# A change to a kernel

A Trainium2 kernel in raw Bass. Each change is traced through the code before it is run; then its result is given, and at the end why.

## The inputs

From the reference program:

~~~python
kernel_name = 'mk_gnn_ffn_d1_gnn_r8_3f4dca'
~~~

The reference program's inputs, by name, type and shape:

~~~text
x: float32 [6250, 256]
src: int32 [100000]
dst: int32 [100000]
L0_gnn_W: float32 [4, 256, 64]
L0_gnn_attn: float32 [4, 128]
L0_gnn_W_out: float32 [256, 256]
L0_ffn_router_w: float32 [8, 256]
L0_ffn_w1: float32 [8, 256, 256]
L0_ffn_b1: float32 [8, 256]
L0_ffn_w2: float32 [8, 256, 256]
L0_ffn_b2: float32 [8, 256]
~~~

## The kernel

This version passes the check below. Parts that the changes do not touch are left out, as marked.

~~~python
from contextlib import ExitStack
import concourse.bass as bass
from concourse import mybir
F32 = mybir.dt.float32
F32R = mybir.dt.float32r
BF16 = mybir.dt.bfloat16
I32 = mybir.dt.int32
U32 = mybir.dt.uint32
ALU = mybir.AluOpType
ACT = mybir.ActivationFunctionType
AX = mybir.AxisListType.X
ENG = mybir.EngineType
P = 128
BIG = 1.0e30
EPS = 1e-5
Q = 125
BT = 16
def gnn_ffn_kernel(nc, x, src, dst, W, attn, W_out, rw, w1, b1, w2, b2, out):
    N, D = x.shape
    E = src.shape[0]
    H, _, DH = W.shape
    NE = rw.shape[0]
    KC = D // P
    HW = DH + 1
    ROW = H * HW
    WIDE = ROW + H
    NB = N // Q
    CH = 800
    NCH = E // CH
    assert NB * Q == N and NCH * CH == E and NCH <= P and NB <= P
    TILES = (E + (P - 1) * NB) // P
    NBAT = -(-max(TILES, (E + P * NB) // P) // BT)
    NTS = NBAT * BT
    G = -(-(NTS + 1) // P)
    GT = G * P
    QUADS = BT // 4
    RING = 3
    AB = 3
    ZW = BT * H
    OHQ = 4
    GB = 3
    GROUPS = -(-NB // GB)
    size = lambda g: min(GB, NB - g * GB)
    parts = lambda g: [range(0, 2)] + ([range(2, 3)] if size(g) == 3 else [])
    START = 8
    PER = 3 * BT
    most = (E + P * NB) // P
    def tiles_of(g):
        nb = min(NB, (g + 1) * GB)
        return NTS if nb == NB else most * nb // NB
    def internal(name, shape, dt=F32):
        return nc.dram_tensor(name, shape, dt, kind="Internal").ap()
# ... lines 53 to 59 left out
    with ExitStack() as ctx:
        def sb(name, shape, dt=F32):
            return ctx.enter_context(nc.sbuf_tensor(name, shape, dt))
# ... lines 63 to 81 left out
        with ExitStack() as st:
            def s1(name, shape, dt=F32):
                return st.enter_context(nc.sbuf_tensor(name, shape, dt))
            def sem(name):
                return st.enter_context(nc.semaphore("p_" + name))
            bank = [st.enter_context(nc.psum_tensor(f"bank{i}", [P, 512], F32)) for i in range(8)]
# ... lines 88 to 94 left out
            CB_ = 10
            NCK = NB // CB_
# ... lines 97 to 155 left out
            SPLIT = 112
            def load_x(eng, c):
                b0 = c * CB_
                eng.dma_start(xall[0:SPLIT, b0:b0 + CB_, :], xv[0:SPLIT, b0:b0 + CB_, :]).then_inc(ld_x[c], 16)
                eng.dma_start(xall[SPLIT:Q, b0:b0 + CB_, :], xv[SPLIT:Q, b0:b0 + CB_, :]).then_inc(ld_x[c], 16)
            RELAT, SRCAT, VALAT = 36, 39, 42
            with nc.Block() as block:
# ... lines 163 to 176 left out
                    def store(m):
                        sp.wait_ge(prc, 2 * m + 2)
                        v = 2 * (m % 2)
                        for lo, hi in ((0, SPLIT), (SPLIT, Q)):
                            sp.dma_start(tv[lo:hi, 2 * m:2 * m + 2, :], hrow[lo:hi, v:v + 2, :]).then_inc(row_st[m % 2], 16)
# ... lines 182 to 228 left out
                    def normal(c):
                        pool.wait_ge(rs_ok, c + 1)
                        for b in range(c * CB_, (c + 1) * CB_):
                            gp.tensor_scalar(xall[0:Q, b, :], xall[0:Q, b, :], mv[0:Q, b, 0:1], rstd[0:Q, b:b + 1],
                                             ALU.subtract, ALU.mult).then_inc(xn_ok, 1)
# ... lines 234 to 251 left out
                    def link(ins):
                        n_dv[0] += 1
                        ins.then_inc(dv, 1)
                        dve.wait_ge(dv, n_dv[0])
# ... lines 256 to 301 left out
                    def norm(c):
                        dve.wait_ge(sd_out, c + 1)
                        b0, b1_ = c * CB_, (c + 1) * CB_
                        v.reciprocal(rstd[0:Q, b0:b1_], sd[0:Q, b0:b1_]).then_inc(rs_ok, 1)
# ... lines 306 to 404 left out
                    def two_banks(a, o_lo, o_hi, wait, n, done):
                        dve.wait_ge(wait, n)
                        v.tensor_copy(o_lo, a[0]).then_inc(done, 1)
                        v.tensor_copy(o_hi, a[1]).then_inc(done, 1)
# ... lines 409 to 433 left out
                def _(pe):
                    T = nc.tensor
# ... lines 436 to 439 left out
                    def turn(b):
                        pe.wait_ge(xn_ok, b + 1)
                        if b >= 2:
                            pe.wait_ge(trc, b - 1)
                        for k in range(KC):
                            t = T.transpose(bank[b % 2][:, k * Q:(k + 1) * Q], xall[0:Q, b, k * P:(k + 1) * P], ident[0:Q, 0:Q])
                        t.then_inc(tr, 1)
                    def product(b):
                        pe.wait_ge(trc, b + 1)
                        if b >= 3:
                            pe.wait_ge(prc, b - 2)
                            pe.wait_ge(dN_ok, b - 2)
                        for k in range(KC):
                            m = T.matmul(bank[2 + b % 3][0:Q, 0:WIDE], xnT[:, b % 2, k, :], wcat[:, k, :], start=k == 0, stop=k == KC - 1)
                        m.then_inc(pr, 1)
                    def turns(a, n, done):
                        for g in range(G):
                            t = T.transpose(bank[6 + g // 4][0:n, g % 4 * P:(g % 4 + 1) * P], a[:, g, :], ident[:])
                        t.then_inc(done, 1)
# ... lines 459 to 481 left out
                def _(act):
                    A = nc.scalar
# ... lines 484 to 490 left out
                    def root(c):
                        b0, b1_ = c * CB_, (c + 1) * CB_
                        act.wait_ge(sd_in, (c + 1) * CB_)
                        A.activation(sd[0:Q, b0:b1_], mv[0:Q, b0:b1_, 1], ACT.Sqrt, bias=eps_sb[0:Q, 0:1]).then_inc(sd_out, 1)
                    def copy_t(b):
                        act.wait_ge(tr, b + 1)
                        if b >= 2:
                            act.wait_ge(pr, b - 1)
                        A.copy(xnT[:, b % 2].rearrange("p k n -> p (k n)"), bank[b % 2][:, 0:KC * Q]).then_inc(trc, 1)
                    def copy_h(b):
                        act.wait_ge(pr, b + 1)
                        m = b // 2
                        if m >= 2:
                            act.wait_ge(row_st[m % 2], 32 * (m // 2))
                        A.copy(hrow[0:Q, b % 4, :], bank[2 + b % 3][0:Q, 0:ROW]).then_inc(prc, 1)
                        A.copy(dN[0:Q, b, :], bank[2 + b % 3][0:Q, ROW:WIDE]).then_inc(dN_ok, 1)
# ... lines 507 to 514 left out
        with ExitStack() as st:
            def s2(name, shape, dt=F32):
                return st.enter_context(nc.sbuf_tensor(name, shape, dt))
            def sem(name):
                return st.enter_context(nc.semaphore("e_" + name))
            agg_ps = st.enter_context(nc.psum_tensor("agg_ps", [P, AB, 512], F32))
            aggf = agg_ps[:, :, :].rearrange("p b c -> p (b c)")
            kbank, hb0, hb1, ob0, ob1 = (st.enter_context(nc.psum_tensor(n, [P, 512], F32))
# ... lines 523 to 530 left out
            iota_ps = kbank[:, 320:320 + P]
            sc_ps = kbank[:, 480:480 + H]
            ring = s2("ring", [P, RING * BT, ROW])
            ring4 = ring[:, :, :].rearrange("p k (h w) -> p k h w", h=H)
            oh = s2("oh", [P, OHQ, 4, P])
            OT = s2("OT", [P, BT * P], BF16)
            flags = s2("flags", [ZW, 2, P + 1])
            masks = s2("masks", [H, 2, 4, BT + 1])
            tabs = s2("tabs", [1, 3, 5, BT], I32)
            dsum, eC, arg = (s2(n, [P, ZW]) for n in ("dsum", "eC", "arg"))
            FR = s2("FR", [ZW, 2 * P])
            Xm = s2("Xm", [ZW, 2, BT])
            EX = s2("EX", [H, 2, 2, BT + 1])
            CC = s2("CC", [H, 2, BT])
            tt_ = s2("tt_", [H, 1])
            DG = s2("DG", [H, H])
            ohF = s2("ohF", [H, P])
            CB = s2("CB", [ZW, 2])
            rho = s2("rho", [ZW, P])
            f2, r2 = FR[:, 0:P], FR[:, P:2 * P]
            scA = s2("scA", [P, H])
            sc = s2("sc", [P, H])
            y = s2("y", [P, 2, GB, D])
            xn = s2("xn", [P, GB, D])
            oT = s2("oT", [P, 2, KC, Q])
            cT = oT[0:NE, :, :, :].rearrange("p b k c -> p (b k c)")[:, 0:GB * Q]
            EVEN = GB * Q + GB * Q % 2
            xTh = s2("xTh", [P, 2, KC, EVEN], F32R)
            xTl = s2("xTl", [P, 2, KC, EVEN], F32R)
            hT = s2("hT", [P, 2, KC, GB * Q])
            den = s2("den", [P, GB, H])
            rden = s2("rden", [P, GB, H])
            stat = s2("stat4", [P, GB, 6])
            mv = s2("mv4", [P, GB, 2])
            sd = s2("sd4", [P, GB])
            rstd = s2("rstd4", [P, GB])
            lg = s2("lg", [P, GB, NE])
            top = s2("top", [P, GB, 8])
            topi = s2("topi", [P, GB, 8], U32)
            topf = s2("topf", [P, GB, 2])
            ex = s2("ex", [P, GB, NE + 2])
            dif = s2("dif", [P, GB, NE + 2])
            sm, rsm, psm, rps = (s2(n, [P, GB]) for n in ("sm", "rsm", "psm", "rps"))
            pr = s2("pr4", [P, GB, 2])
            wt = s2("wt", [P, GB, 2])
            cmb = s2("cmb", [P, 2, GB, NE])
            cmb2 = s2("cmb2", [P, GB, NE])
            S = {n: sem(n) for n in (
                "lk init am zr otc D e eT x1m X CC CBp rho rT arg sc al oh msg rs agg ev "
                "on tt oc pj x1 va sq xk tu uh ul rt lgc dif exr cm ct cc yb yd yi h1 gl y2 ya st tops").split()}
            fld = [sem(f"fld{r}") for r in range(RING)]
            gathered = [sem(f"gathered{r}") for r in range(RING)]
            x_ld = [sem(f"x_ld{u}") for u in range(2)]
            y_st = [sem(f"y_st{u}") for u in range(2)]
            WHY = "worked out on the chip from a block number that is at most NB - 1"
            def loads(eng, ap, top_):
                return nc.values_load_multi_w_load_instructions(ap, engines=[eng], min_val=0, max_val=top_,
                                                                skip_runtime_bounds_check_because=WHY)[1]
            FETCHED = 16 * 4
            fetched = lambda b: FETCHED * (b // RING + 1)
            HC = lambda g, e, f: 2 * NE * g + 2 * e + f + 1
            YC = lambda g, e, i: NE * GB * g + size(g) * e + i + 1
            TC = lambda g, part: 2 * g + part + 1
            NC_ = lambda g: GB * g + size(g)
            bytes_of = lambda g: 16 * (GB * (g // 2) + size(g))
            LAST = START + 3 * GROUPS
            def place(it):
                return ((it - START) // 3, (it - START) % 3 * BT) if it >= START - 3 else (None, 0)
            with nc.Block() as block:
                @block.sync
                def _(sp):
                    def fetch(b):
                        t0 = b * BT
                        r = b % RING
                        if b >= 1:
                            sp.wait_ge(S["D"], b)
                        if b >= 2:
                            sp.wait_ge(S["rho"], b - 1)
                        if b >= 3:
                            sp.wait_ge(S["agg"], BT * (b - 2))
                            sp.wait_ge(S["ev"], BT * (b - 2) - 1)
                            if b > 3:
                                sp.wait_ge(S["rs"], b - 3)
                        sp.dma_start(OT[:, :], relb_d[t0:t0 + BT, :].rearrange("t e -> (t e)").partition_broadcast(P)).then_inc(fld[r], 16)
                        sp.dma_start(flags[:, b % 2, :], flag_d[t0:t0 + BT, :].unsqueeze(1).to_broadcast([BT, H, P + 1])).then_inc(fld[r], 16)
                        sp.dma_start(masks[:, b % 2], mask_d[:, t0:t0 + BT + 1].partition_broadcast(H)).then_inc(fld[r], 16)
                        sp.dma_start(tabs[0:1, b % 3], tab_d[:, t0:t0 + BT].unsqueeze(0)).then_inc(fld[r], 16)
                    def load_x(g):
                        u = g % 2
                        if g >= 2:
                            sp.wait_ge(y_st[u], bytes_of(g - 2))
                        rows_ = loads(ENG.SP, rotI[0:1, g, :], (NB - 1) * Q)
                        for i in range(size(g)):
                            sp.dma_start(y[0:Q, u, i, :], x[bass.ds(rows_[i], Q), :]).then_inc(x_ld[u], 16)
                    def store_y(g):
                        u = g % 2
                        sp.wait_ge(S["ya"], YC(g, NE - 1, size(g) - 1))
                        rows_ = loads(ENG.SP, rotI[0:1, g, :], (NB - 1) * Q)
                        for i in range(size(g)):
                            sp.dma_start(out[bass.ds(rows_[i], Q), :], y[0:Q, u, i, :]).then_inc(y_st[u], 16)
                    fetch(0)
                    for it in range(-1, LAST):
                        if it + 2 < NBAT:
                            fetch(it + 2)
                        p, s = place(it)
                        if p is not None and s == 0:
                            if p >= 1:
                                store_y(p - 1)
                            if p + 1 < GROUPS:
                                load_x(p + 1)
                    store_y(GROUPS - 1)
                    for u in range(2):
                        sp.wait_ge(y_st[u], bytes_of(GROUPS - 1 if (GROUPS - 1) % 2 == u else GROUPS - 2))
                @block.gpsimd
                def _(pool):
                    for b in range(NBAT):
                        for k in range(BT):
                            if b >= RING and k % 4 == 0:
                                pool.wait_ge(S["agg"], BT * (b - RING) + k + 4)
                            t = b * BT + k
                            pool.indirect_dma_start(out=ring[:, b % RING * BT + k, :], out_offset=None, in_=table[:, :],
                                                    in_offset=bass.IndirectOffsetOnAxis(ap=srcE[:, t:t + 1], axis=0)).then_inc(gathered[b % RING], 16)
                @block.vector
                def _(dve):
                    v = nc.vector
                    n_lk = [0]
                    def link(ins):
                        n_lk[0] += 1
                        ins.then_inc(S["lk"], 1)
                        dve.wait_ge(S["lk"], n_lk[0])
                    def pair_(one, two):
                        n_lk[0] += 2
                        one.then_inc(S["lk"], 1)
                        two.then_inc(S["lk"], 1)
                        dve.wait_ge(S["lk"], n_lk[0])
                    def transposed_onehot(b):
                        dve.wait_ge(fld[b % RING], fetched(b))
                        v.tensor_scalar(OT[:, :], OT[:, :], pid[:, 0:1], None, ALU.is_equal).then_inc(S["otc"], 1)
                    def onehot(b, q):
                        free = BT * b + 4 * q - 4 * OHQ + 4
                        if free > 0:
                            dve.wait_ge(S["agg"], free)
                        t0 = b * BT + 4 * q
                        v.tensor_tensor(oh[:, (4 * b + q) % OHQ], iota_ps.unsqueeze(1).to_broadcast([P, 4, P]),
                                        relE[:, t0:t0 + 4].unsqueeze(2).to_broadcast([P, 4, P]), ALU.is_equal).then_inc(S["oh"], 1)
                    def front(b):
                        k0 = b % RING * BT
                        dve.wait_ge(S["D"], b + 1)
                        link(v.tensor_reduce(dsum[:, :], D_ps.rearrange("p (c s) -> p c s", s=3), AX, ALU.add))
                        dve.wait_ge(gathered[b % RING], 16 * BT * (b // RING + 1))
                        zv = dsum[:, :].rearrange("p (k h) -> p k h", h=H)
                        link(v.tensor_tensor(zv, ring4[:, k0:k0 + BT, :, DH], zv, ALU.add))
                        v.scalar_tensor_tensor(eC[:, :], dsum[:, :], 0.2, dsum[:, :], ALU.mult, ALU.max).then_inc(S["e"], 1)
                    def inside(b):
                        kf, kr = flags[:, b % 2, 0:P], flags[:, b % 2, 1:P + 1]
                        dve.wait_ge(S["eT"], b + 1)
                        pair_(v.tensor_tensor_scan(FR[:, 0:P], kf, eT_ps, -BIG, ALU.add, ALU.max),
                              v.tensor_tensor_scan(FR[:, 2 * P - 1:P - 1:-1], kr[:, ::-1], eT_ps[:, ::-1], -BIG, ALU.add, ALU.max))
                        v.tensor_tensor(Xm[:, :, :], FR[:, P - 1:P + 1].unsqueeze(2).to_broadcast([ZW, 2, BT]), kmask[:, :, :],
                                        ALU.mult).then_inc(S["x1m"], 1)
                    def across(b):
                        m, cur = masks[:, b % 2], EX[:, b % 2]
                        a, ga, gb = m[:, 0, :], m[:, 1, :], m[:, 2, :]
                        dve.wait_ge(S["X"], b + 1)
                        pair_(v.tensor_tensor_scan(cur[:, 0, 1:BT + 1], ga[:, 0:BT], X_ps[:, 0, :], cur[:, 0, 0:1], ALU.add, ALU.max),
                              v.tensor_tensor_scan(cur[:, 1, BT - 1::-1], gb[:, BT - 1::-1], X_ps[:, 1, ::-1], -BIG, ALU.add, ALU.max))
                        link(v.scalar_tensor_tensor(tt_[:, :], cur[:, 0, 0:1], cur[:, 1, 0:1], a[:, 0:1], ALU.subtract, ALU.subtract))
                        pair_(v.tensor_tensor(CC[:, 0, :], cur[:, 0, 0:BT], a[:, 0:BT], ALU.add),
                              v.tensor_tensor(CC[:, 1, :], cur[:, 1, 1:BT + 1], a[:, 1:BT + 1], ALU.add))
                        pair_(v.tensor_copy(EX[:, (b + 1) % 2, 0, 0:1], cur[:, 0, BT:BT + 1]),
                              v.tensor_scalar(DG[:, :], ident[0:H, 0:H], tt_[:, 0:1], 0.0, ALU.mult, ALU.min))
                        v.tensor_scalar(ohF[:, :], iotaR[0:H, :], m[:, 3, 0:1], None, ALU.is_equal).then_inc(S["CC"], 1)
                    def whole(b):
                        kf, kr = flags[:, b % 2, 0:P], flags[:, b % 2, 1:P + 1]
                        dve.wait_ge(S["CBp"], b + 1)
                        pair_(v.tensor_tensor(Xm[:, :, :], C_ps, kmask[:, :, :], ALU.mult),
                              v.tensor_copy(scA[:, :], sc_ps))
                        link(v.tensor_reduce(CB[:, :], Xm[:, :, :], AX, ALU.add))
                        pair_(v.tensor_tensor_scan(f2[:, :], kf, eT_ps, CB[:, 0:1], ALU.add, ALU.max),
                              v.tensor_tensor_scan(r2[:, ::-1], kr[:, ::-1], eT_ps[:, ::-1], CB[:, 1:2], ALU.add, ALU.max))
                        v.tensor_tensor(rho[:, :], f2[:, :], r2[:, :], ALU.max).then_inc(S["rho"], 1)
                    def argument(b):
                        dve.wait_ge(S["rT"], b + 1)
                        v.tensor_tensor(arg[:, :], eC[:, :], rT_ps, ALU.subtract).then_inc(S["arg"], 1)
                    def rescale(b):
                        pb = loads(ENG.DVE, tabs[0:1, b % 3, 0, 0:4], (AB - 1) * 512)
                        dve.wait_ge(S["sc"], b + 1)
                        dve.wait_ge(S["agg"], BT * b)
                        dve.wait_ge(S["zr"], BT * b)
                        a = aggf[:, bass.ds(pb[0], ROW)].rearrange("p (h w) -> p h w", h=H)
                        v.tensor_tensor(a, a, sc[:, :].unsqueeze(2).to_broadcast([P, H, HW]), ALU.mult).then_inc(S["rs"], 1)
                    def message(b, q):
                        k0 = b % RING * BT + 4 * q
                        if q == 0:
                            dve.wait_ge(S["al"], 2 * (b + 1))
                        m = ring4[:, k0:k0 + 4, :, 0:DH]
                        al = alpha_ps[:, 4 * H * q:4 * H * (q + 1)].rearrange("p (k h) -> p k h", h=H).unsqueeze(3)
                        v.tensor_tensor(m, m, al.to_broadcast([P, 4, H, DH]), ALU.mult).then_inc(S["msg"], 1)
                    def edges(it, k):
                        b = it + 1
                        if k == 2 and 0 <= it < NBAT:
                            if b < NBAT:
                                dve.wait_ge(S["D"], b + 1)
                            onehot(it, 3)
                        if b >= NBAT:
                            return
                        if k in (4, 8, 15):
                            onehot(b, {4: 0, 8: 1, 15: 2}[k])
                        if k == 15 and b >= 1:
                            rescale(b)
                        if k == 2:
                            front(b)
                        elif k == 3:
                            inside(b)
                        elif k == 5:
                            across(b)
                        elif k == 7:
                            whole(b)
                        elif k == 9:
                            argument(b)
                        elif k == 10 and b + 1 < NBAT:
                            transposed_onehot(b + 1)
                        elif 11 <= k <= 14:
                            message(b, k - 11)
                    acc4 = acc[:, :, :].rearrange("p b (h w) -> p b h w", h=H)
                    def divide(g):
                        n, j0 = size(g), g * GB
                        dve.wait_ge(S["ev"], tiles_of(g))
                        link(v.tensor_scalar(den[0:Q, 0:n, :], acc4[0:Q, j0:j0 + n, :, DH], 1e-8, None, ALU.add))
                        link(v.reciprocal(rden[0:Q, 0:n, :], den[0:Q, 0:n, :]))
                        if g > 0:
                            dve.wait_ge(S["tu"], TC(g - 1, 1))
                        v.tensor_tensor(xn[0:Q, 0:n, :].rearrange("p b (h w) -> p b h w", h=H), acc4[0:Q, j0:j0 + n, :, 0:DH],
                                        rden[0:Q, 0:n, :].unsqueeze(3).to_broadcast([Q, n, H, DH]), ALU.mult).then_inc(S["on"], 1)
                    def residual(g, part):
                        u, blocks = g % 2, parts(g)[part]
                        i0, n = blocks[0], len(blocks)
                        dve.wait_ge(x_ld[u], bytes_of(g))
                        dve.wait_ge(S["pj"], TC(g, part))
                        yb_ = y[0:Q, u, i0:i0 + n, :]
                        v.tensor_tensor(yb_, yb_, ob1[0:Q, 0:n * D].rearrange("p (b d) -> p b d", d=D), ALU.add).then_inc(S["x1"], 1)
                        dve.wait_ge(S["x1"], TC(g, part))
                        for i in blocks:
                            link(v.bn_stats(stat[0:Q, i, :], y[0:Q, u, i, :]))
                    def variance(g):
                        n = size(g)
                        m_, v_, s_ = mv[0:Q, 0:n, 0], mv[0:Q, 0:n, 1], stat[0:Q, 0:n, :]
                        pair_(v.tensor_tensor(m_, s_[:, :, 1], s_[:, :, 4], ALU.add),
                              v.tensor_tensor(v_, s_[:, :, 1], s_[:, :, 4], ALU.subtract))
                        pair_(v.tensor_scalar(m_, m_, 0.5, None, ALU.mult),
                              v.tensor_tensor(v_, v_, v_, ALU.mult))
                        pair_(v.tensor_tensor(s_[:, :, 2], s_[:, :, 2], s_[:, :, 5], ALU.add),
                              v.tensor_scalar(v_, v_, 0.25, None, ALU.mult))
                        v.scalar_tensor_tensor(v_, s_[:, :, 2], 1.0 / D, v_, ALU.mult, ALU.add).then_inc(S["va"], 1)
                    def norm(g):
                        u, n = g % 2, size(g)
                        dve.wait_ge(S["sq"], g + 1)
                        link(v.reciprocal(rstd[0:Q, 0:n], sd[0:Q, 0:n]))
                        for i in range(n):
                            v.tensor_scalar(xn[0:Q, i, :], y[0:Q, u, i, :], mv[0:Q, i, 0:1], rstd[0:Q, i:i + 1], ALU.subtract, ALU.mult).then_inc(S["xk"], 1)
                    def split_x(g, part):
                        u, blocks = g % 2, parts(g)[part]
                        c0, n = blocks[0] * Q, len(blocks)
                        dve.wait_ge(S["uh"], TC(g, part))
                        cols = lambda a: a[:, u, :, c0:c0 + n * Q].rearrange("p k (b c) -> p b k c", c=Q)
                        v.tensor_tensor(cols(xTl), ob1[:, 0:n * KC * Q].rearrange("p (b k c) -> p b k c", k=KC, c=Q), cols(xTh),
                                        ALU.subtract).then_inc(S["ul"], 1)
                    def best_two(g):
                        n = size(g)
                        dve.wait_ge(S["rt"], g + 1)
                        v.tensor_copy(lg[0:Q, 0:n, :], ob1[0:Q, 0:n * NE].rearrange("p (b e) -> p b e", e=NE)).then_inc(S["lgc"], 1)
                        dve.wait_ge(S["lgc"], g + 1)
                        for i in range(n):
                            v.max(top[0:Q, i, :], lg[0:Q, i, :]).then_inc(S["tops"], 1)
                        dve.wait_ge(S["tops"], 2 * GB * g + n)
                        for i in range(n):
                            v.max_index(topi[0:Q, i, :], top[0:Q, i, :], lg[0:Q, i, :]).then_inc(S["tops"], 1)
                        dve.wait_ge(S["tops"], 2 * GB * g + 2 * n)
                    def differences(g):
                        n = size(g)
                        first = top[0:Q, 0:n, 0:1]
                        link(v.tensor_copy(topf[0:Q, 0:n, :], topi[0:Q, 0:n, 0:2]))
                        link(v.tensor_tensor(dif[0:Q, 0:n, 0:NE], lg[0:Q, 0:n, :], first.to_broadcast([Q, n, NE]), ALU.subtract))
                        v.tensor_tensor(dif[0:Q, 0:n, NE:NE + 2], top[0:Q, 0:n, 0:2], first.to_broadcast([Q, n, 2]), ALU.subtract).then_inc(S["dif"], 1)
                    def combine(g):
                        u, n = g % 2, size(g)
                        dve.wait_ge(S["exr"], g + 1)
                        link(v.tensor_reduce(sm[0:Q, 0:n], ex[0:Q, 0:n, 0:NE], AX, ALU.add))
                        link(v.reciprocal(rsm[0:Q, 0:n], sm[0:Q, 0:n]))
                        link(v.tensor_tensor(pr[0:Q, 0:n, :], ex[0:Q, 0:n, NE:NE + 2], rsm[0:Q, 0:n].unsqueeze(2).to_broadcast([Q, n, 2]), ALU.mult))
                        link(v.tensor_reduce(psm[0:Q, 0:n], pr[0:Q, 0:n, :], AX, ALU.add))
                        link(v.tensor_scalar(psm[0:Q, 0:n], psm[0:Q, 0:n], 1e-12, None, ALU.max))
                        link(v.reciprocal(rps[0:Q, 0:n], psm[0:Q, 0:n]))
                        link(v.tensor_tensor(wt[0:Q, 0:n, :], pr[0:Q, 0:n, :], rps[0:Q, 0:n].unsqueeze(2).to_broadcast([Q, n, 2]), ALU.mult))
                        if g >= 2:
                            dve.wait_ge(S["ct"], g - 1)
                        o1, o2 = cmb[0:Q, u, 0:n, :], cmb2[0:Q, 0:n, :]
                        ids = iotaR[0:Q, 0:NE].unsqueeze(1).to_broadcast([Q, n, NE])
                        pair_(v.tensor_tensor(o1, ids, topf[0:Q, 0:n, 0:1].to_broadcast([Q, n, NE]), ALU.is_equal),
                              v.tensor_tensor(o2, ids, topf[0:Q, 0:n, 1:2].to_broadcast([Q, n, NE]), ALU.is_equal))
                        pair_(v.tensor_tensor(o1, o1, wt[0:Q, 0:n, 0:1].to_broadcast([Q, n, NE]), ALU.mult),
                              v.tensor_tensor(o2, o2, wt[0:Q, 0:n, 1:2].to_broadcast([Q, n, NE]), ALU.mult))
                        v.tensor_tensor(o1, o1, o2, ALU.add).then_inc(S["cm"], 1)
                    def begin_y(g):
                        u, n = g % 2, size(g)
                        v.tensor_tensor(y[0:Q, u, 0:n, :], y[0:Q, u, 0:n, :], xn[0:Q, 0:n, :], ALU.add).then_inc(S["yi"], 1)
                    def accumulate(g, e, i):
                        u = g % 2
                        o = ob0 if i != 1 else ob1
                        dve.wait_ge(S["y2"], YC(g, e, i))
                        if e == 0:
                            dve.wait_ge(S["cm"], g + 1)
                            dve.wait_ge(S["yi"], g + 1)
                        else:
                            dve.wait_ge(S["ya"], YC(g, e - 1, i))
                            dve.wait_ge(S["yd"], TC(g, i // 2))
                        v.scalar_tensor_tensor(y[0:Q, u, i, :], o[0:Q, 0:D], cmb[0:Q, u, i, e:e + 1], y[0:Q, u, i, :],
                                               ALU.mult, ALU.add).then_inc(S["ya"], 1)
                    def bias(g, part):
                        u, blocks = g % 2, parts(g)[part]
                        i0, n = blocks[0], len(blocks)
                        dve.wait_ge(S["yb"], TC(g, part))
                        dve.wait_ge(S["ya"], YC(g, 0, size(g) - 1))
                        yb_ = y[0:Q, u, i0:i0 + n, :]
                        v.tensor_tensor(yb_, yb_, ob1[0:Q, 0:n * D].rearrange("p (b d) -> p b d", d=D), ALU.add).then_inc(S["yd"], 1)
                    def experts(g, s):
                        e, j = s // 6, s % 6
                        if j == 1:
                            accumulate(g, e, 0)
                            if e == 1 and size(g) == 3:
                                bias(g, 1)
                        elif j == 3:
                            accumulate(g, e, 1)
                        elif j == 4 and size(g) == 3:
                            accumulate(g, e, 2)
                        elif j == 5 and e == 0:
                            bias(g, 0)
                    def prepare(g, s):
                        if s == 8:
                            divide(g)
                        elif s == 13:
                            residual(g, 0)
                        elif s == 19 and size(g) == 3:
                            residual(g, 1)
                        elif s == 21:
                            variance(g)
                        elif s == 26:
                            norm(g)
                        elif s == 29:
                            split_x(g, 0)
                        elif s == 31 and size(g) == 3:
                            split_x(g, 1)
                        elif s == 36:
                            best_two(g)
                        elif s == 37:
                            differences(g)
                        elif s == 43:
                            combine(g)
                        elif s == 44:
                            begin_y(g)
                    v.tensor_copy(iota_ps, iotaR[:, :]).then_inc(S["init"], 1)
                    for a in (xTh, xTl):
                        v.tensor_scalar(a[:, :, :, EVEN - 1:EVEN], ident[:, 0:2 * KC].rearrange("p (u k c) -> p u k c", u=2, c=1),
                                        0.0, None, ALU.mult).then_inc(S["init"], 1)
                    v.memset(agg_ps[:, :, :], 0.0).then_inc(S["am"], 1)
                    v.memset(EX[:, :, :, :], -BIG).then_inc(S["init"], 1)
                    dve.wait_ge(S["init"], 4)
                    transposed_onehot(0)
                    def blocks(it, k):
                        p, s0 = place(it)
                        if p is not None and 0 <= p < GROUPS:
                            experts(p, s0 + k)
                        if p is not None and p + 1 < GROUPS:
                            prepare(p + 1, s0 + k)
                    for it in range(-1, LAST):
                        for k in range(BT):
                            edges(it, k)
                            blocks(*((it, k - 1) if k > 0 else (it - 1, BT - 1)))
                    blocks(LAST - 1, BT - 1)
                @block.tensor
                def _(pe):
                    T = nc.tensor
                    def d_of_edges(b, half):
                        if half == 0:
                            pe.wait_ge(fld[b % RING], fetched(b))
                            pe.wait_ge(S["otc"], b + 1)
                            if b > 0:
                                pe.wait_ge(S["arg"], b)
                                pe.wait_ge(S["msg"], QUADS * b)
                                pe.wait_ge(S["oh"], QUADS * b - 1)
                        at = loads(ENG.PE, tabs[0:1, b % 3, 2, 8 * half:8 * half + 8], (NB - 1) * 3 * H)
                        for j in range(8):
                            t = 8 * half + j
                            m = T.matmul(D_ps[:, t * 3 * H:(t + 1) * 3 * H], OT[:, t * P:(t + 1) * P], d3[:, bass.ds(at[j], 3 * H)],
                                         start=True, stop=True)
                        if half == 1:
                            m.then_inc(S["D"], 1)
                    def chain(b, k):
                        if k == 3:
                            pe.wait_ge(S["e"], b + 1)
                            T.transpose(eT_ps, eC[:, :], ident[:]).then_inc(S["eT"], 1)
                        elif k == 5:
                            pe.wait_ge(S["x1m"], b + 1)
                            pe.wait_ge(S["oh"], QUADS * b + 1)
                            T.matmul(kbank[0:H, P:P + 2 * BT], sel[:, :], Xm[:, :, :].rearrange("p s k -> p (s k)"), start=True, stop=True).then_inc(S["X"], 1)
                        elif k == 7:
                            pe.wait_ge(S["CC"], b + 1)
                            T.matmul(kbank[0:ZW, P + 32:P + 64], selT[:, :], CC[:, :, :].rearrange("p s k -> p (s k)"), start=True, stop=True)
                            T.matmul(sc_ps, ohF[:, :], DG[:, :], start=True, stop=True).then_inc(S["CBp"], 1)
                        elif k == 9:
                            pe.wait_ge(S["rho"], b + 1)
                            pe.wait_ge(S["oh"], QUADS * b + 2)
                            T.transpose(rT_ps, rho[:, :], ident[0:ZW, 0:ZW]).then_inc(S["rT"], 1)
                    half = {}
                    def bank_of_tiles(b, h):
                        if h == 0:
                            pe.wait_ge(fld[b % RING], fetched(b))
                        half["at"] = loads(ENG.PE, tabs[0:1, b % 3, 0, 8 * h:8 * h + 8], (AB - 1) * 512)
# ... lines 949 to 961 left out
                    def ahead(it, k):
                        if k in (0, 1) and it + 1 < NBAT:
                            d_of_edges(it + 1, k)
                        if k % 8 == 7:
                            b, h = (it, 1) if k == 7 else (it + 1, 0)
                            if 0 <= b < NBAT:
                                bank_of_tiles(b, h)
                    def edges(it, k):
                        if it + 1 < NBAT:
                            chain(it + 1, k)
                        if 0 <= it < NBAT:
                            aggregate(it, k)
                    def exact(out_, lhs, rhs):
                        terms = [(lo, hi2) for (_, lo), (hi2, _) in zip(lhs, rhs)]
                        terms += [(hi, lo2) for (hi, _), (_, lo2) in zip(lhs, rhs)]
                        terms += [(hi, hi2) for (hi, _), (hi2, _) in zip(lhs, rhs)]
                        for j, (a, b_) in enumerate(terms):
                            t = T.matmul(out_, a, b_, start=j == 0, stop=j == len(terms) - 1)
                        return t
                    def hidden(g, e, f):
                        u, w = g % 2, size(g) * Q + size(g) * Q % 2
                        if e == 0 and f == 0:
                            pe.wait_ge(S["init"], 4)
                            pe.wait_ge(S["ul"], TC(g, len(parts(g)) - 1))
                        if HC(g, e, f) > 2:
                            pe.wait_ge(S["gl"], HC(g, e, f) - 2)
                        fs = slice(f * P, (f + 1) * P)
                        exact(hbank[f][:, 0:w], [(w1h[:, e, k, fs], w1l[:, e, k, fs]) for k in range(KC)],
                              [(xTh[:, u, k, 0:w], xTl[:, u, k, 0:w]) for k in range(KC)]).then_inc(S["h1"], 1)
# ... lines 991 to 1022 left out
                    def turn(src_, blocks, done):
                        for j, i in enumerate(blocks):
                            for k in range(KC):
                                t = T.transpose(ob1[:, (j * KC + k) * Q:(j * KC + k + 1) * Q], src_[0:Q, i, k * P:(k + 1) * P], ident[0:Q, 0:Q])
                        t.then_inc(S[done], 1)
                    def after_output(g, e):
                        if 0 <= g < GROUPS:
                            pe.wait_ge(S["ya"], YC(g, e, 1))
# ... lines 1031 to 1066 left out
                    def weights(g):
                        after_output(g - 1, 7)
                        pe.wait_ge(S["lgc"], g + 1)
                        pe.wait_ge(S["cm"], g + 1)
                        for i in range(size(g)):
                            t = T.transpose(ob1[0:NE, i * Q:(i + 1) * Q], cmb[0:Q, g % 2, i, :], ident[0:Q, 0:Q])
                        t.then_inc(S["ct"], 1)
                    def bias(g, part):
                        pe.wait_ge(S["cc"], g + 1)
                        pe.wait_ge(S["ya"], YC(g, 0, 1))
                        if part == 1:
                            pe.wait_ge(S["yd"], TC(g, 0))
                        for j, i in enumerate(parts(g)[part]):
                            t = T.matmul(ob1[0:Q, j * D:(j + 1) * D], cT[:, i * Q:(i + 1) * Q], b2_sb[:, :], start=True, stop=True)
                        t.then_inc(S["yb"], 1)
# ... lines 1082 to 1111 left out
                def _(act):
                    A = nc.scalar
# ... lines 1114 to 1134 left out
                    def evacuate_last():
                        act.wait_ge(S["agg"], NTS)
                        act.wait_ge(S["ev"], NTS - 1)
                        A.copy(acc[:, NB - 1, :], agg_ps[:, (NB - 1) % AB, 0:ROW]).then_inc(S["ev"], 1)
                    def weigh(b):
                        k0 = b % RING * BT
                        act.wait_ge(S["arg"], b + 1)
                        if b > 0:
                            act.wait_ge(S["msg"], QUADS * b)
                            act.wait_ge(S["rs"], b - 1)
                        A.activation(alpha_ps, arg[:, :], ACT.Exp).then_inc(S["al"], 1)
                        A.activation(ring4[:, k0:k0 + BT, :, DH], arg[:, :].rearrange("p (k h) -> p k h", h=H), ACT.Exp).then_inc(S["al"], 1)
                        A.activation(sc[:, :], scA[:, :], ACT.Exp).then_inc(S["sc"], 1)
                    def gelu(g, e, f):
                        w = size(g) * Q
                        act.wait_ge(S["h1"], HC(g, e, f))
                        if 8 * g + e >= 2:
                            g2, e2 = (g, e - 2) if e >= 2 else (g - 1, e + NE - 2)
                            act.wait_ge(S["y2"], YC(g2, e2, size(g2) - 1))
                        A.activation(hT[:, e % 2, f, 0:w], hbank[f][:, 0:w], ACT.Gelu, bias=b1_sb[:, e, f:f + 1]).then_inc(S["gl"], 1)
# ... lines 1155 to 1183 left out
                    def weights(g):
                        act.wait_ge(S["ct"], g + 1)
                        act.wait_ge(S["pj"], TC(g, len(parts(g)) - 1))
                        A.copy(cT[:, 0:size(g) * Q], ob1[0:NE, 0:size(g) * Q]).then_inc(S["cc"], 1)
                    for it in range(-1, LAST):
                        p, s0 = place(it)
                        for k in range(BT):
                            if 0 <= it < NBAT:
                                evacuate(it, k)
                            elif it == NBAT and k == 0:
                                evacuate_last()
                            if k == 10 and it + 1 < NBAT:
                                weigh(it + 1)
                            if p is None:
# ... lines 1198 to 1209 left out
_INS = ['x', 'src', 'dst', 'L0_gnn_W', 'L0_gnn_attn', 'L0_gnn_W_out', 'L0_ffn_router_w', 'L0_ffn_w1', 'L0_ffn_b1', 'L0_ffn_w2', 'L0_ffn_b2']
_OUTS = [((6250, 256), 'float32')]
def kernel(**inputs):
# ... lines 1213 to 1218 left out
    for name in _INS:
        a = _np.ascontiguousarray(inputs[name])
        arrays[f"in_{name}_dram"] = a
        args.append(nc.dram_tensor(f"in_{name}_dram", a.shape, _mybir.dt.from_np(a.dtype), kind="ExternalInput").ap())
    for i, (shape, dtype) in enumerate(_OUTS):
        dt = _mybir.dt.from_np(_np.dtype(dtype))
        args.append(nc.dram_tensor(f"out_{i}_dram", shape, dt, kind="ExternalOutput").ap())
# ... lines 1226 to 1230 left out
~~~

## The check

Each version is built for the chip and then run in the instruction-level simulator with its race detector on. The run must end, and the outputs must be finite and agree with the reference within bounds. A version can fail by a data race, a semaphore race, a deadlock, NaN or inf, wrong values, a read of memory that it has not written, or a refusal by the build. The simulator fills memory that was never written with NaN and refuses most reads of bytes that still belong to an earlier tile.

## Change 1, to the kernel above

~~~diff
--- before.py
+++ after.py
@@ -728,9 +728,9 @@
                         v.tensor_tensor(m, m, al.to_broadcast([P, 4, H, DH]), ALU.mult).then_inc(S["msg"], 1)
                     def edges(it, k):
                         b = it + 1
+                        if k == 2 and b < NBAT:
+                            front(b)
                         if k == 2 and 0 <= it < NBAT:
-                            if b < NBAT:
-                                dve.wait_ge(S["D"], b + 1)
                             onehot(it, 3)
                         if b >= NBAT:
                             return
@@ -738,9 +738,7 @@
                             onehot(b, {4: 0, 8: 1, 15: 2}[k])
                         if k == 15 and b >= 1:
                             rescale(b)
-                        if k == 2:
-                            front(b)
-                        elif k == 3:
+                        if k == 3:
                             inside(b)
                         elif k == 5:
                             across(b)
~~~

### Trace

1. The diff has two hunks, both in the vector engine's `edges(it, k)`.
   - Hunk 1 adds `if k == 2 and b < NBAT: front(b)` ahead of `onehot(it, 3)` and removes the bare `dve.wait_ge(S["D"], b + 1)` before it.
   - Hunk 2 removes `front(b)` from its place after `onehot(it, 3)`, and `elif k == 3` becomes `if`.
   - Touched: `D_ps`, `dsum`, `eC`, `ring4`, `iota_ps`, `relE`, `oh`; semaphores D, gathered, lk, e, agg, oh. No shape or operand changes.

2. Is the removed D wait lost? `front(b)` opens with `dve.wait_ge(S["D"], b + 1)`, so `onehot(it, 3)` is still issued behind it. With b = NBAT neither version waits. That wait survives.

3. Does the chain `if k == 3 / elif ...` behave differently? At k = 2 no other branch matches, and `front` now runs above. For it = -1, b = 0, `front(0)` runs once and no onehot runs. For it = NBAT - 1, only `onehot(it, 3)` runs, then the return. Call counts are unchanged, and so are the totals of oh, e and lk.

4. Can the new order deadlock? `front(b)` waits for D at b + 1 and for `gathered[b % RING]`.
   - For D, PE `d_of_edges(b, 0)` needs oh at `QUADS * b - 1`. For b = 1 that is 3: quads 0, 1 and 2 of batch 0, issued at k = 4, 8 and 15 of it = -1. Quad 3 is not needed.
   - The gather of batch b waits for agg up to `BT * (b - RING) + 16`; for b = 3 that is 16, batch 0 only. At it = 2 the delayed one-hot belongs to batch 2.
   - `onehot(it, 3)` itself waits agg at 16·it + 12 - 16 + 4 = 16·it, the tiles through batch it - 1.
   No printed wait needs the later one-hot in order to reach `front`.

5. What did the old order give PE? Formerly DVE issued `onehot(it, 3)`, then the reduce, the add and the `scalar_tensor_tensor(eC ...)` that increments e. The Trainium skill's PSUM page states that the VectorE queue is strict FIFO, and `link` waits came after the one-hot. PE's `pe.wait_ge(S["e"], b + 1)` therefore came behind the one-hot's PSUM read. Now e is incremented first and the one-hot follows it.

6. Does PE write the one-hot's bank after e? The one-hot reads `iota_ps = kbank[:, 320:320 + P]`. After its wait on e, `chain(b, 3)` runs `T.transpose(eT_ps, eC[:, :], ident[:])`. The definition of `eT_ps` is in left-out lines 523 to 530, so its bank has to come from printed facts.
   - `agg_ps` takes AB = 3 banks, and kbank, hb0, hb1, ob0 and ob1 are the other five.
   - The hidden products and GELU use `hbank`; projections, turns and bias use the ob banks. `chain` carries no wait for GELU or output reads, so `eT_ps` there would collide with ACT or DVE reads.
   - kbank columns 128 to 191 hold the X and C products, 320 to 447 iota, and 480 onward `sc_ps`. Columns 0 to 127 are exactly the width P that a transpose of `eC` needs.
   - Two of PE's other chain steps guard themselves against iota readers: k = 5 waits oh at 4b + 1, k = 9 waits oh at 4b + 2. The step at k = 3 has only e, which fits a bank that e used to protect.
   This places `eT_ps` in kbank, by inference but a tight one.

7. The first such trip is it = 0, b = 1. DVE's `scalar_tensor_tensor` brings e to 2; DVE then passes agg ≥ 0 (`free` is 0, so no wait) and reads iota over 128 partitions and 4 × 128 elements, taking oh from 3 to 4. PE at k = 3 waits e ≥ 2 and transposes. Between the two nothing waits: PE does not wait for oh = 4 there, and DVE waits for eT only in `inside(1)`, after the one-hot. A middle trip, it = 5, b = 6, has the same pair: e = 7 releases PE while the one-hot takes oh to 24.

8. Do different columns save it? The skill's PSUM page makes a TensorE write and a VectorE read of one bank and quadrant collide even at disjoint columns. The transpose writes partitions 0 to ZW - 1 and the one-hot reads all 128, so quadrant 0 at least is shared.

9. Remaining places: `dsum` and `eC` are still written by the same engine after the previous batch's `argument`, and PE's aggregate (partly left out) receives the same oh counts in the same order. Nothing else is exposed.

10. Forecast: the run can proceed, but `onehot(it, 3)` reading kbank and PE's `eT_ps` transpose into it are unordered from it = 0 on. The race detector is expected to report a PSUM bank conflict. The remaining doubt is the unprinted `eT_ps` line.

Verdict before the run: it fails with a data race (chance of passing: 8 in 100).

### Result

The version failed with a data race.

~~~text
PsumBankConflict: PSUM bank conflict (core 0): PE WRITE(kbank) and the earlier DVE READ(kbank) both use PSUM bank 3, partitions 0-31, and nothing orders them: the earlier instruction is DVE instruction #256 and engine PE is only synchronized with DVE instructions through #255.
Prior Instruction I-5603 : DVE TensorTensor out=[dt.float32@oh_set+1536:[[2048, 128], [1, 512]]] in=[dt.float32@kbank_set+320:[[512, 128], [0, 4], [1, 128]], dt.bfloat16@relE_set+12:[[896, 128], [1, 4], [0, 128]]] op=AluOpType.is_equal  update:S[e_oh]++1
Current Instruction I-12463 :  PE Matmult wait:S[e_e]>=2 out=[dt.float32@kbank_set:[[512, 64], [1, 128]]] in=[dt.float32@ident_set:[[128, 128], [1, 128]], dt.float32@eC_set:[[64, 128], [1, 64]]] start_tensor_calc=True stop_tensor_calc=True is_transpose=True tile_size=(128, 64) tile_position=(0, 0)  update:S[e_eT]++1
~~~

## Trying a fix

Steps 5 to 7 found it: instruction #256, update e_oh, is batch 0's last one-hot on kbank+320, and the PE transpose has only e_e >= 2. `chain(b, 3)` must also wait oh at `QUADS * b`; waiting there keeps `front` first. The waits at k = 5 and 9 already cover it.

~~~diff
--- before.py
+++ after.py
@@ -927,4 +927,6 @@
                         if k == 3:
                             pe.wait_ge(S["e"], b + 1)
+                            if b > 0:
+                                pe.wait_ge(S["oh"], QUADS * b)
                             T.transpose(eT_ps, eC[:, :], ident[:]).then_inc(S["eT"], 1)
                         elif k == 5:
~~~

At trip it = b - 1 the delayed one-hot raises oh to 4b, so the transpose starts after every iota read of batch b - 1. That one-hot needs agg only at 16(b - 1), from matmuls before the new wait, and before the change e already implied it, so no cycle is expected. Batch 0 has no delayed one-hot. The remaining risk is a left-out access that relied on e coming after the one-hot. Chance of passing: 93 in 100.

The patched version passed the check.

The pass confirms that the wait closes the race and brings no deadlock; the patched version was not run on a chip. It cures the fault: `front` stays first on DVE, but the transpose for `eT_ps` gives up its overlap with the one-hot. "Batch 0 has no delayed one-hot" is false: its quad 3 runs at it = 0; only b = 0 has none before it. The claim about agg's matmuls rests partly on left-out `aggregate` lines.

## Why change 1 failed

In the passing kernel the one-hot stood ahead of `front`, so e followed it in the FIFO queue and covered its read.

The deciding rule is the Trainium skill's PSUM page: a TensorE write and a VectorE access to one bank and quadrant at once collide, even at disjoint columns. The read is issued just as e releases PE, so a chip would likely raise `PSUM_COLLISION` and corrupt the read (not run).

The trace in hindsight. Steps 5 to 8 decided it and hold. Step 6 placed `eT_ps` by inference over left-out lines, and the message settles it: `kbank` from column 0, 128 columns, 64 partitions. Step 8 claimed quadrant 0 at least, and the message names partitions 0-31.

Step 9's remark on `aggregate` rests on partly left-out code. The data race stopped the first run, so it did not test step 4's absence of deadlock to the end. The patched version has the same DVE order and ran to the end, which bears step 4 out.

To carry over. When a PSUM access is moved past the instruction whose semaphore releases another engine, check whether anything that engine does before a wait that covers the moved access touches the same bank and quadrant, whatever the columns.
